# Gated graph network over an adjacency matrix, followed by edge layers

A Trainium2 kernel in raw Bass, and a series of changes to it. Each change is traced through the code, then its result is given.

The kernel makes step tables from the edge list, builds a dense adjacency matrix `adj`, runs five gated recurrent steps on it and then edge layers that gather node rows. In `build_adjacency`, VectorE fills the `dst_hot` and `src_hot` rings with one-hot tiles, TensorE adds 586 matmuls into eight PSUM banks, and ScalarE copies each of the 196 finished bands to `stage`, from which SP moves it into `adj`. Band g lies in bank (g + 1) % 8: `counted` says which matmuls are done, `free` how many banks have been cleared with `zeros`, `staged` how many bands are copied out, and `laid` which `stage` slots have been stored. In `node_stage`, SP loads `dst_rows` into `hot_all` in four chunks, each with its own semaphore `hot_in`. In the first edge pass `turned_hot` waits for a chunk's semaphore and rewrites `hot_all` in place.

## The inputs

The reference program's inputs, by name, type and shape:

~~~text
x: float32 [3125, 128]
src: int32 [50000]
dst: int32 [50000]
edge_weight: float32 [50000]
L0_gnn_W_msg: float32 [128, 128]
L0_gnn_b_msg: float32 [128]
L0_gnn_W_ih: float32 [384, 128]
L0_gnn_W_hh: float32 [384, 128]
L0_gnn_b_ih: float32 [384]
L0_gnn_b_hh: float32 [384]
L1_gnn_We0: float32 [256, 128]
L1_gnn_be0: float32 [128]
L1_gnn_Wn0: float32 [256, 128]
L1_gnn_bn0: float32 [128]
L1_gnn_We1: float32 [384, 128]
L1_gnn_be1: float32 [128]
L1_gnn_Wn1: float32 [256, 128]
L1_gnn_bn1: float32 [128]
L1_gnn_We2: float32 [384, 128]
L1_gnn_be2: float32 [128]
L1_gnn_Wn2: float32 [256, 128]
L1_gnn_bn2: float32 [128]
~~~

## The kernel

This version passes the check below. Parts that the changes do not touch are left out, as marked.

~~~python
from contextlib import ExitStack
import concourse.bass as bass
from concourse import mybir
F32 = mybir.dt.float32
BF16 = mybir.dt.bfloat16
F16 = mybir.dt.float16
I32 = mybir.dt.int32
U32 = mybir.dt.uint32
ALU = mybir.AluOpType
ACT = mybir.ActivationFunctionType
AXIS_X = mybir.AxisListType.X
P = 128
NODES = 3125
EDGES = 50000
D = 128
GRU_STEPS = 5
EPS = 1e-5
WINDOWS = -(-NODES // P)
PADDED = WINDOWS * P
LAST = NODES - (WINDOWS - 1) * P
TILES = -(-EDGES // P)
TCH = 4
SPANS = 8
SPAN = -(-NODES // SPANS)
BAND = P // SPANS
BANDS = -(-NODES // BAND)
BAND_STEPS = EDGES // P + BANDS
HOT_BATCH = 8
BAND_ROOM = -(-BAND_STEPS // HOT_BATCH) * HOT_BATCH
SPAN_MUL, SPAN_SHIFT = 1341, 19
QUAD = 4
QUADS = -(-(EDGES // P + WINDOWS) // QUAD)
STEPS = QUADS * QUAD
HOT_CHUNKS = (0, 8, 32, 64, QUADS)
CHUNK = 512
CHUNKS = -(-NODES // CHUNK)
NO_NODE = 4095
class Marks:
    def __init__(self, sem, base=0):
        self.sem, self.base, self.n = sem, base, 0
    def on(self, ins):
        self.n += 1
        ins.then_inc(self.sem, 1)
        return self.base + self.n
def build(nc, x, xT, src, dst, edge_weight, W_msgT, b_msg, W_ihT, W_hhT, b_ih, b_hh,
          We0, be0, Wn0, bn0, We1, be1, Wn1, bn1, We2, be2, Wn2, bn2, out, debug=None):
    ctx = ExitStack()
    with ctx:
        psum = ctx.enter_context(nc.psum_tensor("psum", [P, 8, CHUNK], F32))
        def sb(name, shape, dt):
            return ctx.enter_context(nc.sbuf_tensor(name, shape, dt))
# ... lines 52 to 59 left out
        dst_rows = nc.dram_tensor("dst_rows", (STEPS * P,), BF16, kind="Internal").ap()
        tables = [nc.dram_tensor(f"{name}_table", (P, STEPS), dt, kind="Internal").ap()
                  for name, dt in (("src", I32), ("dst", F32), ("weight", F32))]
        with ExitStack() as l0:
            def l0_sb(name, shape, dt):
                return l0.enter_context(nc.sbuf_tensor(name, shape, dt))
# ... lines 66 to 97 left out
        def _(sp):
            start = 0
            for i in range(1, len(used) + 1):
                if i == len(used) or used[i] != used[i - 1] + 1:
                    sp.sem_clear(range(used[start], used[i - 1] + 1))
                    start = i
def step_tables(nc, src, dst, edge_weight, l0_inputs, psum, keep, hT, params, dst_rows, tables):
    xT, W_msgT, b_msg, W_ihT, W_hhT, b_ih, b_hh = l0_inputs
    with ExitStack() as ctx:
        def sb(name, shape, dt):
            return ctx.enter_context(nc.sbuf_tensor(name, shape, dt))
        def sem(name):
            return ctx.enter_context(nc.semaphore(name))
        W = WINDOWS
# ... lines 112 to 122 left out
        HALF = BANDS // 2
        OTHERS = W - 1
# ... lines 125 to 155 left out
        @block.gpsimd
        def _(pool):
            nc.gpsimd.memset(raw["dst"][:, TCH - 1, :], int(NO_NODE)).then_inc(padded, 1)
            nc.gpsimd.memset(raw["src"][:, TCH - 1, :], 0).then_inc(padded, 1)
            nc.gpsimd.memset(raw["weight"][:, TCH - 1, :], 0.0).then_inc(padded, 1)
            nc.gpsimd.iota(step_i[:], [[1, BAND_ROOM]], 0, 0).then_inc(iotas, 1)
            nc.gpsimd.iota(lane_i[:], [[0, 1]], 0, 1).then_inc(iotas, 1)
            nc.gpsimd.memset(keep["ones"][:], 1.0).then_inc(iotas, 1)
            nc.gpsimd.iota(keep["span_h"], [[1, SPAN]], 0, 0,
                           allow_small_or_imprecise_dtypes=True).then_inc(iotas, 1)
        def over_banks(bank, n):
            return psum[:, bank:bank + 2, :].rearrange("p b c -> p (b c)")[:, 0:n]
        @block.vector
        def _(dve):
            v = Marks(vec)
            def after(ins):
                dve.wait_ge(vec, v.on(ins))
# ... lines 173 to 209 left out
            v.on(nc.vector.tensor_tensor(keep["band_end"][:], psum[0:1, 0, 4:4 + BANDS],
                                         step_f[0:1, 1:1 + BANDS], ALU.add))
            dve.wait_ge(spread, 1)
            after(nc.vector.scalar_tensor_tensor(out=band_tile[:], in0=over_banks(1, BAND_ROOM), scalar=-1.0,
# ... lines 214 to 240 left out
            v.on(nc.vector.memset(hT[:, NODES:PADDED], 0.0))
            for i, of in enumerate((hT[:, 0:NODES], params["w_msg"][:], params["b_rep"][:])):
                v.on(nc.vector.tensor_reduce(params["largest"][:, i:i + 1], of, AXIS_X, ALU.max,
                                             apply_absolute_value=True))
# ... lines 245 to 252 left out
            v.on(nc.vector.tensor_copy(weight_e[:], psum[:, 6, 0:STEPS]))
            done["tables"] = v.n
            for q in range(TCH):
                n_q = min(P, STEPS - q * P)
# ... lines 257 to 260 left out
        def _(pe):
            ones = keep["ones"]
            def over_tiles(out, lhsT, rhs):
                for q in range(TCH):
                    mm = nc.tensor.matmul(out, lhsT(q), rhs(q), start=(q == 0), stop=(q == TCH - 1))
                return mm
            pe.wait_ge(vec, done["full"])
            pe.wait_ge(iotas, 3)
            for i in range(2):
                over_tiles(psum[0:HALF, 0, i:i + 1], lambda q: full_below[:, q, i * HALF:(i + 1) * HALF],
                           lambda q: ones[:, 0:1])
            over_tiles(psum[0:OTHERS, 0, 2:3], lambda q: full_below[:, q, SPANS - 1:BANDS - 1:SPANS],
                       lambda q: ones[:, 0:1])
            over_tiles(psum[0:1, 0, 4:4 + BANDS], lambda q: ones[:, 0:1],
                       lambda q: full_below[:, q, :]).then_inc(counted, 1)
            pe.wait_ge(vec, done["reached"])
            for b, (a, n) in enumerate(((0, CHUNK), (CHUNK, BAND_ROOM - CHUNK))):
                for i in range(2):
                    mm = nc.tensor.matmul(psum[:, 1 + b, 0:n], ones[0:HALF, :], reached[0:HALF, i, a:a + n],
                                          start=(i == 0), stop=(i == 1))
            mm.then_inc(spread, 1)
            pe.wait_ge(vec, done["reached_w"])
            nc.tensor.matmul(psum[:, 3, 0:STEPS], ones[0:OTHERS, :], reached_w[0:OTHERS, :],
                             start=True, stop=True).then_inc(spread, 1)
            pe.wait_ge(vec, done["pick"])
            for bank, name in ((4, "key"), (6, "place")):
                for b, (a, n) in enumerate(((0, CHUNK), (CHUNK, BAND_ROOM - CHUNK))):
                    mm = over_tiles(psum[:, bank + b, 0:n], lambda q: rows[name][:, q, :],
                                    lambda q: pick[:, q, a:a + n])
                mm.then_inc(picked, 1)
            pe.wait_ge(vec, done["rows"])
            pe.wait_ge(edges_in["weight"], 48)
            for bank, name in ((4, "dst"), (5, "src"), (6, "weight")):
                if bank == 4:
                    pe.wait_ge(vec, done["key"])
                if bank == 6:
                    pe.wait_ge(vec, done["place"])
                over_tiles(psum[:, bank, 0:STEPS], lambda q: rows[name][:, q, :],
                           lambda q: pick_w[:, q, :]).then_inc(picked, 1)
            pe.wait_ge(vec, done["dst_e"])
            for q in range(TCH):
                n = min(P, STEPS - q * P)
                nc.tensor.transpose(psum[0:n, q, 0:P], dst_e[:, q * P:q * P + n],
                                    keep["ident"][:]).then_inc(turned, 1)
        @block.sync
        def _(sp):
            sp.wait_ge(padded, 3)
            for n, dram in (("dst", dst), ("src", src), ("weight", edge_weight)):
                full = dram[0:q_full * P * P].rearrange("(q r p) -> r q p", p=P, r=P)
                sp.dma_start(raw[n][:, 0:q_full, :], full).then_inc(edges_in[n], 16)
                part = dram[q_full * P * P:whole * P].rearrange("(r p) -> r p", p=P)
                sp.dma_start(raw[n][0:q_rows, q_full, :], part).then_inc(edges_in[n], 16)
                tail = dram[whole * P:EDGES].rearrange("(r p) -> r p", r=1)
                sp.dma_start(raw[n][q_rows:q_rows + 1, q_full, 0:rest], tail).then_inc(edges_in[n], 16)
            sp.dma_start(hT[:, 0:NODES], xT).then_inc(loads, 16)
            for name, dram in (("w_msg", W_msgT), ("w_ih", W_ihT), ("w_hh", W_hhT)):
                sp.dma_start(params[name][:], dram).then_inc(loads, 16)
            sp.dma_start(params["b_rep"][:], b_msg.rearrange("(a n) -> a n", a=1)
                         .broadcast_to([P, D])).then_inc(loads, 16)
            for name, dram in (("b_i", b_ih), ("b_h", b_hh)):
                with nc.allow_non_contiguous_dma(reason="384 biases, one a partition"):
                    sp.dma_start(params[name][:], dram.rearrange("(g p) -> p g", p=P)).then_inc(loads, 16)
            sp.wait_ge(vec, done["tables"])
            for name, made in zip(tables, (src_e, dst_e, weight_e)):
                sp.dma_start(name, made[:]).then_inc(tables_out, 16)
            sp.wait_ge(vec, done["dst_t"])
            for q in range(TCH):
                n = min(P, STEPS - q * P)
                sp.dma_start(dst_rows[q * P * P:(q * P + n) * P].rearrange("(r p) -> r p", p=P),
                             dst_t[0:n, q, :]).then_inc(tables_out, 16)
            sp.wait_ge(tables_out, 16 * (TCH + 3))
            sp.wait_ge(loads, 7 * 16)
def build_adjacency(nc, psum, keep, adj):
    with ExitStack() as ctx:
        def sb(name, shape, dt):
            return ctx.enter_context(nc.sbuf_tensor(name, shape, dt))
        def sem(name):
            return ctx.enter_context(nc.semaphore(name))
        MOVES, BATCHES, STAGES, BANKS, AT_ONCE = 16, 3, 6, 8, 14
        span_h, key_h, place_f = keep["span_h"], keep["key_h"], keep["place_f"]
        src_hot = sb("src_hot", [P, MOVES, SPAN], F16)
        dst_hot = sb("dst_hot", [P, BATCHES, HOT_BATCH, P], F16)
        stage = sb("stage", [P, STAGES, SPAN], F16)
        zeros = sb("zeros", [P, SPAN], F32)
        zeroed = sem("zeroed")
        src_on = sem("src_on")
        dst_on = sem("dst_on")
        counted = sem("counted_a")
        free = sem("bank_free")
        staged = sem("staged")
        laid = [sem(f"laid{i}") for i in range(STAGES)]
        block = ctx.enter_context(nc.Block())
        @block.gpsimd
        def _(pool):
            nc.gpsimd.memset(zeros[:], 0.0).then_inc(zeroed, 1)
            pool.wait_ge(zeroed, 1)
            last = (BANDS - 1) % SPANS * BAND + BAND
            nc.gpsimd.memset(adj[last:P, WINDOWS - 1, :], 0.0).then_inc(zeroed, 1)
        @block.vector
        def _(dve):
            for s in range(BAND_STEPS):
                if s % HOT_BATCH == 0:
                    b = s // HOT_BATCH
                    if b >= BATCHES:
                        dve.wait_ge(counted, (b - BATCHES + 1) * HOT_BATCH)
                    nc.vector.tensor_tensor(
                        dst_hot[:, b % BATCHES, :, :],
                        span_h[:, 0:P].unsqueeze(1).broadcast_to([P, HOT_BATCH, P]),
                        key_h[:, s:s + HOT_BATCH].unsqueeze(2).broadcast_to([P, HOT_BATCH, P]),
                        ALU.is_equal).then_inc(dst_on, 1)
                if s >= MOVES:
                    dve.wait_ge(counted, s - MOVES + 1)
                nc.vector.tensor_scalar(src_hot[:, s % MOVES, :], span_h, place_f[:, s:s + 1], None,
                                        ALU.is_equal).then_inc(src_on, 1)
        @block.tensor
        def _(pe):
            for s in range(BAND_STEPS):
                if s % AT_ONCE == 0:
                    n = min(AT_ONCE, BAND_STEPS - s)
                    _, values = nc.values_load_multi_w_load_instructions(
                        keep["band_i"][0:1, s:s + n], engines=(mybir.EngineType.PE,),
                        min_val=1, max_val=BANDS,
                        skip_runtime_bounds_check_because="a band's number is a sum over the bands after the first")
                nth = values[s % AT_ONCE]
                bank = nc.s_assert_within(nth & (BANKS - 1), 0, BANKS - 1,
                                          skip_runtime_bounds_check_because="three bits of the band's number")
                pe.wait_ge(dst_on, s // HOT_BATCH + 1)
                pe.wait_ge(src_on, s + 1)
                pe.wait_ge(free, nth & 255)
                nc.tensor.matmul(psum[:, bass.ds(bank, 1), 0:SPAN],
                                 dst_hot[:, s // HOT_BATCH % BATCHES, s % HOT_BATCH, :],
                                 src_hot[:, s % MOVES, :], start=False, stop=False,
                                 skip_group_check=True).then_inc(counted, 1)
        @block.scalar
        def _(act):
            nc.scalar.preload_act_table(ACT.Copy)
            act.wait_ge(zeroed, 1)
            for b in range(BANKS):
                nc.scalar.copy(psum[:, (b + 1) % BANKS, 0:SPAN], zeros[:]).then_inc(free, 1)
            for g in range(BANDS):
                if g % AT_ONCE == 0:
                    _, ends = nc.values_load_multi_w_load_instructions(
                        keep["band_end"][0:1, g:g + AT_ONCE], engines=(mybir.EngineType.Activation,),
                        min_val=1, max_val=BAND_STEPS)
                act.wait_ge(counted, ends[g % AT_ONCE])
                if g >= STAGES:
                    act.wait_ge(laid[g % STAGES], 16 * (g // STAGES))
                nc.scalar.copy(stage[:, g % STAGES, :], psum[:, (g + 1) % BANKS, 0:SPAN]).then_inc(staged, 1)
                if 1 <= g <= BANDS - BANKS:
                    act.wait_ge(staged, g)
                    nc.scalar.copy(psum[:, g % BANKS, 0:SPAN], zeros[:]).then_inc(free, 1)
        @block.sync
        def _(sp):
            for g in range(BANDS):
                a = g % SPANS * BAND
                sp.wait_ge(staged, g + 1)
                sp.dma_start(adj[a:a + BAND, g // SPANS, :].rearrange("d (a b) -> d a b", a=SPANS),
                             stage[:, g % STAGES, :]).then_inc(laid[g % STAGES], 16)
            for i in range(STAGES):
                sp.wait_ge(laid[i], 16 * len(range(i, BANDS, STAGES)))
            sp.wait_ge(zeroed, 2)
def chunk_width(c):
    return min(CHUNK, NODES - c * CHUNK)
def group_tiles(g):
    return range(4 * g, min(4 * g + 4, WINDOWS))
def gated_steps(nc, psum, keep, hT, params, adj):
    with ExitStack() as ctx:
        def sb(name, shape, dt):
            return ctx.enter_context(nc.sbuf_tensor(name, shape, dt))
        def sem(name):
            return ctx.enter_context(nc.semaphore(name))
        parts = sb("parts", [P, WINDOWS, 2, P], F16)
        scaled_m = sb("scaled_m", [P, 2, CHUNK], F32)
        agg = sb("agg", [P, 2, CHUNK], F32)
        r, z, n = (keep["gate_room"][:, i * CHUNK:(i + 1) * CHUNK] for i in range(3))
        b_rz = sb("b_rz", [P, 2], F32)
        of_all = sb("of_all", [3, 1], F32)
        spread3 = sb("spread3", [3, 3], F32)
        limits = sb("limits", [P, 3], F32)
        scales = sb("scales", [P, 2], F32)
        w_msg, w_ih, w_hh, b_rep, b_i, b_h = (
# ... lines 442 to 457 left out
        M_BANKS, AGG_BANK = (0, 1, 2), 3
        R_BANK, Z_BANK, IN_BANK, HN_BANK = 4, 5, 6, 7
        AHEAD = len(M_BANKS)
        EARLY = 5
        EXPONENT, TOP, TWICE = 0x7F800000, float((127 + 127 + 14) << 23), float((127 + 127) << 23)
# ... lines 463 to 465 left out
        def _(dve):
            m = Marks(setup)
            def after(ins):
                dve.wait_ge(setup, m.on(ins))
# ... lines 470 to 489 left out
            def scale(s, g):
                k = len(group_tiles(g))
                dve.wait_ge(messages, s * CHUNKS + g + 1)
                nc.vector.scalar_tensor_tensor(
                    out=scaled_m[:, g % 2, 0:k * P].rearrange("p (t d) -> p t d", d=P),
                    in0=psum[:, M_BANKS[g % AHEAD], 0:k * P].rearrange("p (t d) -> p t d", d=P),
                    scalar=scales[:, 0:1], in1=b_rep[:].unsqueeze(1).broadcast_to([P, k, D]),
                    op0=ALU.mult, op1=ALU.add).then_inc(scaled, 1)
            def split(s, g):
# ... lines 499 to 503 left out
            def split_groups(s, groups):
                if groups[0] or not isinstance(s, int):
                    dve.wait_ge(low, s * CHUNKS + groups[0])
                scale(s, groups[0])
# ... lines 508 to 567 left out
            def sum_chunk(at, cols, n_cols):
                pe.wait_ge(agg_out, at - 1)
                sum_over(cols, n_cols, range(WINDOWS)).then_inc(summed, 1)
# ... lines 571 to 591 left out
            def start_step(s):
                for g in range(AHEAD):
                    make_messages(s, g)
# ... lines 595 to 616 left out
        @block.scalar
        def _(act):
            def split(s, g):
                k = len(group_tiles(g))
                act.wait_ge(scaled, s * CHUNKS + g + 1)
                nc.scalar.activation(parts[:, 4 * g:4 * g + k, 0, :],
                                     scaled_m[:, g % 2, 0:k * P].rearrange("p (t d) -> p t d", d=P),
                                     ACT.Copy).then_inc(high, 1)
            def take_sum(at, slot, n_cols):
                act.wait_ge(summed, at)
                nc.scalar.activation(agg[:, slot, 0:n_cols], psum[:, AGG_BANK, 0:n_cols],
                                     ACT.Copy, scale=scales[:, 1:2]).then_inc(agg_out, 1)
            def gate(at, n_cols):
                act.wait_ge(gates, at)
                act.wait_ge(h_new, at + CHUNKS - 1)
                nc.scalar.activation(r[:, 0:n_cols], psum[:, R_BANK, 0:n_cols], ACT.Sigmoid,
                                     bias=b_rz[:, 0:1]).then_inc(r_on, 1)
                nc.scalar.activation(z[:, 0:n_cols], psum[:, Z_BANK, 0:n_cols], ACT.Sigmoid,
                                     bias=b_rz[:, 1:2]).then_inc(z_on, 1)
                act.wait_ge(n_pre, at)
                nc.scalar.activation(n[:, 0:n_cols], n[:, 0:n_cols], ACT.Tanh,
                                     bias=b_i[:, 2:3]).then_inc(n_on, 1)
            nc.scalar.preload_act_table(ACT.Sigmoid)
            act.wait_ge(setup, at["scales"])
            def step(s, last):
                first = s * CHUNKS
# ... lines 643 to 666 left out
def add_and_norm(nc, tag, v, base, result, psum, keep, hT):
    with ExitStack() as ctx:
        def sb(name, shape, dt):
            return ctx.enter_context(nc.sbuf_tensor(name + tag, shape, dt))
        def sem(name):
            return ctx.enter_context(nc.semaphore(name + tag))
        BATCHES = (range(0, 1), range(1, 3), range(3, 5), range(5, 7))
# ... lines 674 to 687 left out
        def tiles(batch):
            return range(group_tiles(batch[0])[0], group_tiles(batch[-1])[-1] + 1)
# ... lines 690 to 697 left out
        def _(sp):
            if base is not None:
                for b, batch in enumerate(BATCHES):
                    for to, dram in parts(base, batch):
                        if b == len(BATCHES) - 1:
                            sp.wait_ge(cleared, 1)
                        sp.dma_start(to, dram).then_inc(base_in[b], 16)
            if result is not None:
                n = 0
                for batch in BATCHES:
                    sp.wait_ge(scaled, tiles(batch)[-1] + 1)
                    for rows, dram in parts(result, batch):
                        sp.dma_start(dram, rows).then_inc(stored, 16)
                        n += 16
                sp.wait_ge(stored, n)
        @block.tensor
        def _(pe):
            for g in range(CHUNKS):
                for i, t in enumerate(group_tiles(g)):
                    mm = nc.tensor.transpose(psum[:, g, i * P:(i + 1) * P], hT[:, t * P:(t + 1) * P],
                                             keep["ident"][:])
                mm.then_inc(turned, 1)
            if result is None:
                for g in range(CHUNKS):
                    pe.wait_ge(scaled, group_tiles(g)[-1] + 1)
                    for i, t in enumerate(group_tiles(g)):
                        mm = nc.tensor.transpose(psum[:, g, i * P:(i + 1) * P], v[:, t, :],
                                                 keep["ident"][:])
                    mm.then_inc(back, 1)
        @block.vector
        def _(dve):
            m = Marks(vec)
            if base is not None:
                nc.vector.memset(v[:, full, :], 0.0).then_inc(cleared, 1)
            for b, batch in enumerate(BATCHES):
                if base is not None:
                    dve.wait_ge(base_in[b], 16 * len(list(parts(base, batch))))
                for g in batch:
                    k = len(group_tiles(g))
                    v_g = v[:, 4 * g:4 * g + k, :]
                    dve.wait_ge(turned, g + 1)
                    dve.wait_ge(vec, m.on(nc.vector.tensor_tensor(
                        v_g, psum[:, g, 0:k * P].rearrange("p (t d) -> p t d", d=D), v_g, ALU.add)))
                    for t in group_tiles(g):
                        m.on(nc.vector.bn_stats(stats[:, t, :], v[:, t, :]))
                dve.wait_ge(vec, m.n)
                for t in tiles(batch):
                    m.on(nc.vector.bn_aggr(moments[:, t, :], stats[:, t, :]))
                dve.wait_ge(vec, m.n)
                ts = slice(tiles(batch)[0], tiles(batch)[-1] + 1)
                at[b] = m.on(nc.vector.tensor_scalar(spread[:, ts], moments[:, ts, 1], EPS, None, ALU.add))
            for b, batch in enumerate(BATCHES):
                ts = slice(tiles(batch)[0], tiles(batch)[-1] + 1)
                dve.wait_ge(rooted, b + 1)
                dve.wait_ge(vec, m.on(nc.vector.reciprocal(spread[:, ts], spread[:, ts])))
                for t in tiles(batch):
                    nc.vector.tensor_scalar(v[:, t, :], v[:, t, :], moments[:, t, 0:1], spread[:, t:t + 1],
                                            ALU.subtract, ALU.mult).then_inc(scaled, 1)
        @block.scalar
        def _(act):
            nc.scalar.preload_act_table(ACT.Sqrt)
            for b, batch in enumerate(BATCHES):
                ts = slice(tiles(batch)[0], tiles(batch)[-1] + 1)
                act.wait_ge(vec, at[b])
                nc.scalar.activation(spread[:, ts], spread[:, ts], ACT.Sqrt).then_inc(rooted, 1)
            if result is None:
                for g in range(CHUNKS):
                    n = chunk_width(g)
                    act.wait_ge(back, g + 1)
                    nc.scalar.activation(hT[:, g * CHUNK:g * CHUNK + n], psum[:, g, 0:n],
                                         ACT.Copy).then_inc(back_out, 1)
def edge_layers(nc, weights, psum, keep, hT, dst_rows, tables, debug):
    with ExitStack() as ctx:
        def sb(name, shape, dt):
            return ctx.enter_context(nc.sbuf_tensor(name, shape, dt))
        t = {
# ... lines 774 to 777 left out
            "src_i": sb("src_i", [P, STEPS], I32),
            "hot_all": sb("hot_all", [P, STEPS * P], BF16),
        }
        t["hot_in"] = [ctx.enter_context(nc.semaphore(f"hot_in{i}")) for i in range(len(HOT_CHUNKS) - 1)]
        for name, shape in (("w_n", [P, 2, D]), ("b_n", [P, 1]), ("w_ab", [P, 2 * D]), ("b_rep_e", [P, D])):
            t[name] = sb(name, shape, F32)
        p_dram = nc.dram_tensor("p_dram", (NODES, D), F32, kind="Internal").ap()
        e_dram = [nc.dram_tensor(f"e{i}_dram", (QUADS, P, QUAD * P), F32, kind="Internal").ap()
                  for i in range(2)]
        first_loads = weight_loads(t, None, weights[0][0:2])
        node_stage(nc, "_first", False, True, psum, hT, t, p_dram, first_loads, tables, dst_rows)
        for l, (We, be, Wn, bn) in enumerate(weights):
            more = l + 1 < len(weights)
            clear_semaphores(nc)
# ... lines 792 to 797 left out
def weight_loads(t, update, products):
    loads = []
    if update is not None:
        Wn, bn = update
        loads += [(t["w_n"][:], Wn.rearrange("(h p) d -> p h d", p=P)),
                  (t["b_n"][:], bn.rearrange("(p a) -> p a", a=1))]
    if products is not None:
        We, be = products
        loads += [(t["w_ab"][:, 0:D], We[0:D, :]), (t["w_ab"][:, D:2 * D], We[D:2 * D, :]),
                  (t["b_rep_e"][:], be.rearrange("(a n) -> a n", a=1).broadcast_to([P, D]))]
    return loads
def node_stage(nc, tag, update, products, psum, hT, t, p_dram, loads=(), tables=None,
               dst_rows=None):
    with ExitStack() as ctx:
        def sb(name, shape, dt):
            return ctx.enter_context(nc.sbuf_tensor(name + tag, shape, dt))
        def sem(name):
            return ctx.enter_context(nc.semaphore(name + tag))
        p_sb = sb("p_sb", [P, WINDOWS, D], F32)
        residue = sb("residue_q", [P, 2, 2, D], F32)
        w_in = sem("weights_in")
        updated = sem("updated")
        x_on = sem("x_on")
        product = sem("product")
        p_out = sem("p_out")
        high, mid = sem("q_high"), sem("q_mid")
        resid, low = sem("q_resid"), sem("q_low")
        stored = sem("p_stored")
        tabs = sem("tabs_in")
        made = sem("made")
        pairs = [range(a, min(a + 2, WINDOWS)) for a in range(0, WINDOWS, 2)] if products else []
        N = len(pairs)
        q_parts = t["q_parts"]
        P_BANKS, U_BANKS = 6, 2
        def bank(i, half):
            k = len(pairs[i])
            return psum[:, i % P_BANKS, 0:k * 2 * D].rearrange("p (k h d) -> p k h d", k=k, h=2)[:, :, half, :]
        def load_hot(sp, i):
            a, b = HOT_CHUNKS[i] * QUAD * P, HOT_CHUNKS[i + 1] * QUAD * P
            sp.dma_start(t["hot_all"][:, a:b], dst_rows[a:b].rearrange("(a n) -> a n", a=1)
                         .broadcast_to([P, b - a])).then_inc(t["hot_in"][i], 16)
        block = ctx.enter_context(nc.Block())
        @block.sync
        def _(sp):
            for to, dram in loads:
                sp.dma_start(to, dram).then_inc(w_in, 16)
            if tables is not None:
                for i, to in enumerate((t["src_i"], t["dst_loc"], t["weight"])):
                    sp.dma_start(to[:], tables[i]).then_inc(tabs, 16)
                load_hot(sp, 0)
            if products:
                starts = (0, 4, 7, 10, N - 1)
                for a, b in zip(starts, starts[1:]):
                    sp.wait_ge(p_out, b)
                    sp.dma_start(p_dram[a * 2 * P:b * 2 * P, :].rearrange("(t p) d -> p t d", p=P),
                                 p_sb[:, a * 2:b * 2, :]).then_inc(stored, 16)
                sp.wait_ge(p_out, N)
                sp.dma_start(p_dram[(WINDOWS - 1) * P:NODES, :],
                             p_sb[0:LAST, WINDOWS - 1, :]).then_inc(stored, 16)
                if tables is not None:
                    for i in range(1, len(HOT_CHUNKS) - 1):
                        load_hot(sp, i)
                sp.wait_ge(stored, 16 * len(starts))
        @block.gpsimd
        def _(pool):
            if products:
                if update:
                    pool.wait_ge(updated, CHUNKS)
                nc.gpsimd.memset(t["agg_t"][:], 0.0).then_inc(made, 1)
            if tables is not None:
                pool.wait_ge(tabs, 48)
        @block.tensor
        def _(pe):
            def new_x(c):
                n = chunk_width(c)
                o = psum[:, P_BANKS + c % U_BANKS, 0:n]
                if c >= U_BANKS:
                    pe.wait_ge(x_on, c - U_BANKS + 1)
                nc.tensor.matmul(o, t["w_n"][:, 0, :], hT[:, c * CHUNK:c * CHUNK + n],
                                 start=True, stop=False)
                nc.tensor.matmul(o, t["w_n"][:, 1, :], t["agg_t"][:, c * CHUNK:c * CHUNK + n],
                                 start=False, stop=True).then_inc(updated, 1)
            if loads:
                pe.wait_ge(w_in, 16 * len(loads))
            if update:
                for c in range(CHUNKS if not products else U_BANKS):
                    new_x(c)
            for i, pair in enumerate(pairs):
                if update:
                    pe.wait_ge(x_on, i // 2 + 1)
                if i >= P_BANKS:
                    pe.wait_ge(p_out, i - P_BANKS + 1)
                    pe.wait_ge(resid, i - P_BANKS + 1)
                for k, w in enumerate(pair):
                    mm = nc.tensor.matmul(psum[:, i % P_BANKS, k * 2 * D:(k + 1) * 2 * D],
                                          hT[:, w * P:(w + 1) * P], t["w_ab"][:], start=True, stop=True)
                mm.then_inc(product, 1)
                if update and i % 2 == 0 and i // 2 + U_BANKS < CHUNKS:
                    new_x(i // 2 + U_BANKS)
        @block.scalar
        def _(act):
            def take_x(c):
                n = chunk_width(c)
                act.wait_ge(updated, c + 1)
                nc.scalar.activation(hT[:, c * CHUNK:c * CHUNK + n], psum[:, P_BANKS + c % U_BANKS, 0:n],
                                     ACT.Relu, bias=t["b_n"][:, 0:1]).then_inc(x_on, 1)
            def second_part(i):
                a, k = pairs[i][0], len(pairs[i])
                act.wait_ge(resid, i + 1)
                nc.scalar.activation(q_parts[:, a:a + k, 1, :], residue[:, i % 2, 0:k, :],
                                     ACT.Copy).then_inc(mid, 1)
            if update:
                for c in range(CHUNKS if not products else U_BANKS):
                    take_x(c)
            for i, pair in enumerate(pairs):
                a, k = pair[0], len(pair)
                act.wait_ge(product, i + 1)
                nc.scalar.activation(q_parts[:, a:a + k, 0, :], bank(i, 1), ACT.Copy).then_inc(high, 1)
                if update and i % 2 == 0 and i // 2 + U_BANKS < CHUNKS:
                    take_x(i // 2 + U_BANKS)
                if i >= 1:
                    second_part(i - 1)
            if pairs:
                second_part(N - 1)
        @block.vector
        def _(dve):
            def third_part(i):
                a, k = pairs[i][0], len(pairs[i])
                dve.wait_ge(mid, i + 1)
                nc.vector.tensor_tensor(q_parts[:, a:a + k, 2, :], residue[:, i % 2, 0:k, :],
                                        q_parts[:, a:a + k, 1, :], ALU.subtract).then_inc(low, 1)
            if loads:
                dve.wait_ge(w_in, 16 * len(loads))
            for i, pair in enumerate(pairs):
                a, k = pair[0], len(pair)
                dve.wait_ge(high, i + 1)
                if i >= 2:
                    dve.wait_ge(low, i - 1)
                nc.vector.tensor_tensor(residue[:, i % 2, 0:k, :], bank(i, 1), q_parts[:, a:a + k, 0, :],
                                        ALU.subtract).then_inc(resid, 1)
                nc.vector.tensor_tensor(p_sb[:, a:a + k, :], bank(i, 0),
                                        t["b_rep_e"][:].unsqueeze(1).broadcast_to([P, k, D]),
                                        ALU.add).then_inc(p_out, 1)
                if i >= 1:
                    third_part(i - 1)
            if pairs:
                third_part(N - 1)
def edge_pass(nc, tag, Wc, psum, keep, t, is_first, p_dram, e_before, e_after, next_loads):
    with ExitStack() as ctx:
        def sb(name, shape, dt):
            return ctx.enter_context(nc.sbuf_tensor(name + tag, shape, dt))
        def sem(name):
            return ctx.enter_context(nc.semaphore(name + tag))
        WIDE = QUAD * P
        ROWS, BEFORE, AFTER = 8, 4, 3
        AT_ONCE = 4
# ... lines 954 to 956 left out
        after = sb("after", [P, AFTER, WIDE], F32)
        hot_w = sb("hot_w", [P, 2, QUAD, P], F32)
        hot_all = t["hot_all"]
        w_in = sem("w_in")
        rows_in = [sem(f"rows{j}") for j in range(ROWS)]
# ... lines 962 to 973 left out
        E_BANKS, T_BANKS, A_BANKS = (0, 1, 2), (3, 4), (5, 6, 7)
        def windows_of(q, engine):
            n = min(AT_ONCE, QUADS - q) * QUAD
            _, windows = nc.values_load_multi_w_load_instructions(
                keep["win_i"][0:1, q * QUAD:q * QUAD + n], engines=(engine,), min_val=0, max_val=WINDOWS - 1,
                skip_runtime_bounds_check_because="every step's window is a sum of at most one window's number")
            return windows
        block = ctx.enter_context(nc.Block())
        @block.gpsimd
        def _(pool):
            for q in range(QUADS):
                if q >= ROWS:
                    pool.wait_ge(summed, q - ROWS + 1)
                for m in range(QUAD):
                    s = q * QUAD + m
                    nc.gpsimd.indirect_dma_start(
                        out=rows[:, q % ROWS, m * D:(m + 1) * D], out_offset=None, in_=p_dram,
                        in_offset=bass.IndirectOffsetOnAxis(ap=t["src_i"][:, s:s + 1].bitcast(U32), axis=0),
                    ).then_inc(rows_in[q % ROWS], 16)
        @block.sync
        def _(sp):
            if e_before is not None:
                sp.dma_start(w_c[:], Wc).then_inc(w_in, 16)
            def load_before(q):
                sp.dma_start(before[:, q % BEFORE, :], e_before[q]).then_inc(before_in[q % BEFORE], 16)
            if e_before is not None:
                for q in range(BEFORE):
                    load_before(q)
            for to, dram in next_loads:
                sp.dma_start(to, dram).then_inc(next_in, 16)
            for q in range(QUADS):
                if e_before is not None and q + BEFORE < QUADS:
                    sp.wait_ge(spread, q + 1)
                    load_before(q + BEFORE)
                if e_after is not None:
                    sp.wait_ge(after_on, q + 1)
                    sp.dma_start(e_after[q], after[:, q % AFTER, :]).then_inc(stored[q % AFTER], 16)
            sp.wait_ge(next_in, 16 * len(next_loads))
            if e_after is not None:
                for j in range(AFTER):
                    sp.wait_ge(stored[j], 16 * len(range(j, QUADS, AFTER)))
        @block.tensor
        def _(pe):
# ... lines 1017 to 1036 left out
            def turn_and_sum(q):
                e = rows[:, q % ROWS, :]
                pe.wait_ge(e_on, q + 1)
                if e_after is not None:
# ... lines 1041 to 1045 left out
                    mm.then_inc(e_turned, 1)
                pe.wait_ge(hot_on, (q + 1) * QUAD)
                if q >= len(A_BANKS):
                    pe.wait_ge(agg_on, (q - len(A_BANKS) + 1) * QUAD)
                for m in range(QUAD):
                    mm = nc.tensor.matmul(psum[:, A_BANKS[q % len(A_BANKS)], m * P:(m + 1) * P],
# ... lines 1052 to 1062 left out
        @block.scalar
        def _(act):
            nc.scalar.preload_act_table(ACT.Relu)
            def relu(q):
                e = rows[:, q % ROWS, :]
                act.wait_ge(added, q + 1)
                nc.scalar.activation(e, e, ACT.Relu).then_inc(e_on, 1)
            def take(q):
                act.wait_ge(e_turned, q + 1)
                if q >= AFTER:
                    act.wait_ge(stored[q % AFTER], 16 * (q // AFTER))
                nc.scalar.activation(after[:, q % AFTER, :], psum[:, T_BANKS[q % len(T_BANKS)], 0:WIDE],
                                     ACT.Copy).then_inc(after_on, 1)
            for q in range(QUADS):
                relu(q)
                if e_after is not None and q >= 1:
                    take(q - 1)
            if e_after is not None:
                take(QUADS - 1)
        @block.vector
        def _(dve):
            def turned_hot(q):
                if q in HOT_CHUNKS:
                    dve.wait_ge(t["hot_in"][HOT_CHUNKS.index(q)], 16)
                hot = hot_all[:, q * WIDE:(q + 1) * WIDE]
                nc.vector.tensor_scalar(hot, hot, keep["lane_f"][:, 0:1], None, ALU.is_equal
                                        ).then_inc(hot_t_on, 1)
            def weighted_hot(q, m):
                s = q * QUAD + m
                nc.vector.tensor_scalar(hot_w[:, q % 2, m, :], keep["col_f"][:], t["dst_loc"][:, s:s + 1],
                                        t["weight"][:, s:s + 1], ALU.is_equal, ALU.mult).then_inc(hot_on, 1)
            def add(q):
                row = rows[:, q % ROWS, :]
                dve.wait_ge(spread, q + 1)
                dve.wait_ge(rows_in[q % ROWS], 16 * QUAD * (q // ROWS + 1))
                nc.vector.tensor_tensor(row, psum[:, E_BANKS[q % len(E_BANKS)], 0:WIDE], row,
                                        ALU.add).then_inc(added, 1)
            def gather_up(q, m, window):
                if q or m:
                    dve.wait_ge(agg_on, q * QUAD + m)
                a = t["agg_t"][:, bass.ds(window * P, P)]
                nc.vector.tensor_tensor(a, psum[:, A_BANKS[q % len(A_BANKS)], m * P:(m + 1) * P], a,
                                        ALU.add).then_inc(agg_on, 1)
            if is_first:
                turned_hot(0)
                turned_hot(1)
            for q in range(2):
                for m in range(QUAD):
                    weighted_hot(q, m)
            for q in range(QUADS):
                add(q)
                if is_first and q + 2 < QUADS:
                    turned_hot(q + 2)
                if q >= 1:
                    if (q - 1) % AT_ONCE == 0:
                        windows = windows_of(q - 1, mybir.EngineType.DVE)
                    dve.wait_ge(summed, q)
                    for m in range(QUAD):
                        gather_up(q - 1, m, windows[(q - 1) % AT_ONCE * QUAD + m])
                        if q + 1 < QUADS:
                            weighted_hot(q + 1, m)
            dve.wait_ge(summed, QUADS)
            for m in range(QUAD):
                gather_up(QUADS - 1, m, windows[(QUADS - 1) % AT_ONCE * QUAD + m])
_INS = ["x", "src", "dst", "edge_weight", "L0_gnn_W_msg", "L0_gnn_b_msg", "L0_gnn_W_ih", "L0_gnn_W_hh",
# ... lines 1128 to 1130 left out
_TRANSPOSED = ("L0_gnn_W_msg", "L0_gnn_W_ih", "L0_gnn_W_hh")
def kernel(**inputs):
# ... lines 1133 to 1143 left out
    for name, a in laid:
        arrays[f"in_{name}"] = a
        args.append(nc.dram_tensor(f"in_{name}", a.shape, mybir.dt.from_np(a.dtype),
                                   kind="ExternalInput").ap())
    out = nc.dram_tensor("out", (NODES, D), F32, kind="ExternalOutput").ap()
# ... lines 1149 to 1152 left out
~~~

## The check

Each version is built for the chip and then run in the instruction-level simulator with its race detector on. The run must end, and the outputs must be finite and agree with the reference within bounds. A version can fail by a data race (a PSUM bank conflict among them), a semaphore race, a deadlock, NaN or inf, wrong values, a read of memory that it has not written, or a refusal by the build. The simulator fills memory that was never written with NaN and refuses most reads of bytes that still belong to an earlier tile.

## Change 1, to the kernel above

~~~diff
--- before.py
+++ after.py
@@ -336,7 +336,7 @@
             return ctx.enter_context(nc.sbuf_tensor(name, shape, dt))
         def sem(name):
             return ctx.enter_context(nc.semaphore(name))
-        MOVES, BATCHES, STAGES, BANKS, AT_ONCE = 16, 3, 6, 8, 14
+        MOVES, BATCHES, STAGES, BANKS, AT_ONCE = 8, 2, 4, 8, 14
         span_h, key_h, place_f = keep["span_h"], keep["key_h"], keep["place_f"]
         src_hot = sb("src_hot", [P, MOVES, SPAN], F16)
         dst_hot = sb("dst_hot", [P, BATCHES, HOT_BATCH, P], F16)
@@ -353,7 +353,6 @@
         @block.gpsimd
         def _(pool):
             nc.gpsimd.memset(zeros[:], 0.0).then_inc(zeroed, 1)
-            pool.wait_ge(zeroed, 1)
             last = (BANDS - 1) % SPANS * BAND + BAND
             nc.gpsimd.memset(adj[last:P, WINDOWS - 1, :], 0.0).then_inc(zeroed, 1)
         @block.vector
@@ -396,7 +395,7 @@
             nc.scalar.preload_act_table(ACT.Copy)
             act.wait_ge(zeroed, 1)
             for b in range(BANKS):
-                nc.scalar.copy(psum[:, (b + 1) % BANKS, 0:SPAN], zeros[:]).then_inc(free, 1)
+                nc.scalar.copy(psum[:, b, 0:SPAN], zeros[:]).then_inc(free, 1)
             for g in range(BANDS):
                 if g % AT_ONCE == 0:
                     _, ends = nc.values_load_multi_w_load_instructions(
@@ -406,9 +405,8 @@
                 if g >= STAGES:
                     act.wait_ge(laid[g % STAGES], 16 * (g // STAGES))
                 nc.scalar.copy(stage[:, g % STAGES, :], psum[:, (g + 1) % BANKS, 0:SPAN]).then_inc(staged, 1)
-                if 1 <= g <= BANDS - BANKS:
-                    act.wait_ge(staged, g)
-                    nc.scalar.copy(psum[:, g % BANKS, 0:SPAN], zeros[:]).then_inc(free, 1)
+                if g + BANKS < BANDS:
+                    nc.scalar.copy(psum[:, (g + 1) % BANKS, 0:SPAN], zeros[:]).then_inc(free, 1)
         @block.sync
         def _(sp):
             for g in range(BANDS):
@@ -832,10 +830,6 @@
         def bank(i, half):
             k = len(pairs[i])
             return psum[:, i % P_BANKS, 0:k * 2 * D].rearrange("p (k h d) -> p k h d", k=k, h=2)[:, :, half, :]
-        def load_hot(sp, i):
-            a, b = HOT_CHUNKS[i] * QUAD * P, HOT_CHUNKS[i + 1] * QUAD * P
-            sp.dma_start(t["hot_all"][:, a:b], dst_rows[a:b].rearrange("(a n) -> a n", a=1)
-                         .broadcast_to([P, b - a])).then_inc(t["hot_in"][i], 16)
         block = ctx.enter_context(nc.Block())
         @block.sync
         def _(sp):
@@ -844,7 +838,10 @@
             if tables is not None:
                 for i, to in enumerate((t["src_i"], t["dst_loc"], t["weight"])):
                     sp.dma_start(to[:], tables[i]).then_inc(tabs, 16)
-                load_hot(sp, 0)
+                for i, (a, b) in enumerate(zip(HOT_CHUNKS, HOT_CHUNKS[1:])):
+                    a, b = a * QUAD * P, b * QUAD * P
+                    sp.dma_start(t["hot_all"][:, a:b], dst_rows[a:b].rearrange("(a n) -> a n", a=1)
+                                 .broadcast_to([P, b - a])).then_inc(t["hot_in"][i], 16)
             if products:
                 starts = (0, 4, 7, 10, N - 1)
                 for a, b in zip(starts, starts[1:]):
@@ -854,9 +851,6 @@
                 sp.wait_ge(p_out, N)
                 sp.dma_start(p_dram[(WINDOWS - 1) * P:NODES, :],
                              p_sb[0:LAST, WINDOWS - 1, :]).then_inc(stored, 16)
-                if tables is not None:
-                    for i in range(1, len(HOT_CHUNKS) - 1):
-                        load_hot(sp, i)
                 sp.wait_ge(stored, 16 * len(starts))
         @block.gpsimd
         def _(pool):
~~~

The change shortens the `src_hot`, `dst_hot` and `stage` rings, removes GpSimd's wait between its two memsets, clears PSUM banks in another order and without the `staged` wait, and issues all `hot_all` loads early through an inline loop. Two things are to be checked: whether each value of `free` admits a matmul only to a cleared bank, and whether `zeroed` at 1 means that `zeros` is written.

PE waits on `pe.wait_ge(free, nth & 255)` and writes bank `nth & (BANKS - 1)`. The first band has `nth` 1, so it needs `free` at 1 and writes bank 1. The clears now take `psum[:, b, 0:SPAN]` from b = 0, so `free` at 1 covers bank 0 only. That is a fault. The clear after each copy to `stage` is another, since it no longer waits for that copy's read.

Both memsets raise `zeroed`, and Pool now issues the second with no wait for the first. `zeros` spans 128 partitions; `last` is 3 * 16 + 16 = 64, so the second memset writes partitions 64 to 127. The Trainium skill's GPSIMD page states that consecutive Pool instructions are no barrier between Q7 cores, each of which serves its own 16 of an instruction's partitions. Counted from each memset's first partition, partition 64 falls to core 4 in the first memset and to core 0 in the second, so two cores can write the same partitions at once. This hazard is met first: ScalarE clears nothing until `act.wait_ge(zeroed, 1)`.

Verdict: it fails with a data race.

Result: the version failed with a data race.

~~~text
RaceCondition: Serialization hazard (Pool instruction with Q7 core 4 writing SBUF partitions 64-79 then Pool instruction with Q7 core 0 writing SBUF partitions 64-79): the earlier instruction is Pool instruction #13 and engine Pool is only synchronized with Pool instructions through #12 when the current instruction issues; two Q7 cores both reading, or both writing, the same 16 SBUF partitions at the same time can corrupt data and hang the Pool engine (seen on trn2 hardware). Make the Pool engine wait for the earlier instruction's completion before it issues the current one.
Earlier instruction:
I-252 :  PL Memset out=[dt.float32@zeros_set:[[391, 128], [1, 391]]] mode=Const constant=0  update:S[zeroed]++1
Current instruction:
[cut]
~~~

## Change 2, to the kernel above

~~~diff
--- before.py
+++ after.py
@@ -336,7 +336,7 @@
             return ctx.enter_context(nc.sbuf_tensor(name, shape, dt))
         def sem(name):
             return ctx.enter_context(nc.semaphore(name))
-        MOVES, BATCHES, STAGES, BANKS, AT_ONCE = 16, 3, 6, 8, 14
+        MOVES, BATCHES, STAGES, BANKS, AT_ONCE = 8, 2, 4, 8, 14
         span_h, key_h, place_f = keep["span_h"], keep["key_h"], keep["place_f"]
         src_hot = sb("src_hot", [P, MOVES, SPAN], F16)
         dst_hot = sb("dst_hot", [P, BATCHES, HOT_BATCH, P], F16)
@@ -406,9 +406,8 @@
                 if g >= STAGES:
                     act.wait_ge(laid[g % STAGES], 16 * (g // STAGES))
                 nc.scalar.copy(stage[:, g % STAGES, :], psum[:, (g + 1) % BANKS, 0:SPAN]).then_inc(staged, 1)
-                if 1 <= g <= BANDS - BANKS:
-                    act.wait_ge(staged, g)
-                    nc.scalar.copy(psum[:, g % BANKS, 0:SPAN], zeros[:]).then_inc(free, 1)
+                if g + BANKS < BANDS:
+                    nc.scalar.copy(psum[:, (g + 1) % BANKS, 0:SPAN], zeros[:]).then_inc(free, 1)
         @block.sync
         def _(sp):
             for g in range(BANDS):
@@ -832,10 +831,6 @@
         def bank(i, half):
             k = len(pairs[i])
             return psum[:, i % P_BANKS, 0:k * 2 * D].rearrange("p (k h d) -> p k h d", k=k, h=2)[:, :, half, :]
-        def load_hot(sp, i):
-            a, b = HOT_CHUNKS[i] * QUAD * P, HOT_CHUNKS[i + 1] * QUAD * P
-            sp.dma_start(t["hot_all"][:, a:b], dst_rows[a:b].rearrange("(a n) -> a n", a=1)
-                         .broadcast_to([P, b - a])).then_inc(t["hot_in"][i], 16)
         block = ctx.enter_context(nc.Block())
         @block.sync
         def _(sp):
@@ -844,7 +839,10 @@
             if tables is not None:
                 for i, to in enumerate((t["src_i"], t["dst_loc"], t["weight"])):
                     sp.dma_start(to[:], tables[i]).then_inc(tabs, 16)
-                load_hot(sp, 0)
+                for i, (a, b) in enumerate(zip(HOT_CHUNKS, HOT_CHUNKS[1:])):
+                    a, b = a * QUAD * P, b * QUAD * P
+                    sp.dma_start(t["hot_all"][:, a:b], dst_rows[a:b].rearrange("(a n) -> a n", a=1)
+                                 .broadcast_to([P, b - a])).then_inc(t["hot_in"][i], 16)
             if products:
                 starts = (0, 4, 7, 10, N - 1)
                 for a, b in zip(starts, starts[1:]):
@@ -854,9 +852,6 @@
                 sp.wait_ge(p_out, N)
                 sp.dma_start(p_dram[(WINDOWS - 1) * P:NODES, :],
                              p_sb[0:LAST, WINDOWS - 1, :]).then_inc(stored, 16)
-                if tables is not None:
-                    for i in range(1, len(HOT_CHUNKS) - 1):
-                        load_hot(sp, i)
                 sp.wait_ge(stored, 16 * len(starts))
         @block.gpsimd
         def _(pool):
~~~

The change shortens the three rings in `build_adjacency`, clears each bank right after its copy to `stage` without a wait on `staged`, and replaces `load_hot` with an early inline loop. Two things are to be checked: whether the bank's copy into `stage` has finished reading before the clear writes that bank, and whether `dst_rows` is complete before all four loads into `hot_all` are issued.

`nc.scalar.copy(stage[:, g % STAGES, :], psum[:, (g + 1) % BANKS, 0:SPAN])` reads a bank, and for g below 188 the next copy writes `zeros` over the same bank. At g = 0 both name bank 1. The waits on `counted` and `laid` stand ahead of the read. The copy announces the end of its read on `staged`, and ScalarE does not wait on it here. The Trainium skill's ScalarE page states that back-to-back ACTIVATEs overlap by about 93 ns, so a place later in the queue does not prove that the earlier instruction is done. The write to bank 1 is unordered against the read.

The three tables and the four pieces of `dst_rows` raise `tables_out` to 7 * 16 = 112, and SP passes `sp.wait_ge(tables_out, 16 * (TCH + 3))` at the end of `step_tables`. SP also issues the `hot_all` loads, so their source is complete. That place holds, and the race stands in the first clear that follows a copy to `stage`.

Verdict: it fails with a data race.

Result: the version failed with a data race.

~~~text
RaceCondition: Single-core race (core 0)
WRITE(psum) without proper synchronization with prior op READ(psum) which is Activation instruction #9, but this WRITE is only synchronized with Activation instructions through #1.
Prior Instruction I-11127 : ACT TensorCopy wait:S[counted_a]>=R[Activation_tmp_load_band_end_10999] out=[dt.float16@stage_set:[[1564, 128], [1, 391]]] in=[dt.float32@psum_set+512:[[4096, 128], [1, 391]]]  update:S[staged]++1
Current Instruction I-11128 : ACT TensorCopy out=[dt.float32@psum_set+512:[[4096, 128], [1, 391]]] in=[dt.float32@zeros_set:[[391, 128], [1, 391]]]  update:S[bank_free]++1
~~~

## Change 3, to the kernel above

~~~diff
--- before.py
+++ after.py
@@ -336,7 +336,7 @@
             return ctx.enter_context(nc.sbuf_tensor(name, shape, dt))
         def sem(name):
             return ctx.enter_context(nc.semaphore(name))
-        MOVES, BATCHES, STAGES, BANKS, AT_ONCE = 16, 3, 6, 8, 14
+        MOVES, BATCHES, STAGES, BANKS, AT_ONCE = 8, 2, 4, 8, 14
         span_h, key_h, place_f = keep["span_h"], keep["key_h"], keep["place_f"]
         src_hot = sb("src_hot", [P, MOVES, SPAN], F16)
         dst_hot = sb("dst_hot", [P, BATCHES, HOT_BATCH, P], F16)
@@ -406,9 +406,9 @@
                 if g >= STAGES:
                     act.wait_ge(laid[g % STAGES], 16 * (g // STAGES))
                 nc.scalar.copy(stage[:, g % STAGES, :], psum[:, (g + 1) % BANKS, 0:SPAN]).then_inc(staged, 1)
-                if 1 <= g <= BANDS - BANKS:
-                    act.wait_ge(staged, g)
-                    nc.scalar.copy(psum[:, g % BANKS, 0:SPAN], zeros[:]).then_inc(free, 1)
+                if g + BANKS < BANDS:
+                    act.wait_ge(staged, g + 1)
+                    nc.scalar.copy(psum[:, (g + 1) % BANKS, 0:SPAN], zeros[:]).then_inc(free, 1)
         @block.sync
         def _(sp):
             for g in range(BANDS):
@@ -854,9 +854,6 @@
                 sp.wait_ge(p_out, N)
                 sp.dma_start(p_dram[(WINDOWS - 1) * P:NODES, :],
                              p_sb[0:LAST, WINDOWS - 1, :]).then_inc(stored, 16)
-                if tables is not None:
-                    for i in range(1, len(HOT_CHUNKS) - 1):
-                        load_hot(sp, i)
                 sp.wait_ge(stored, 16 * len(starts))
         @block.gpsimd
         def _(pool):
~~~

The change shortens the three rings in `build_adjacency`, clears each bank in the iteration that copies it to `stage`, behind a wait on `staged`, and removes the later `load_hot` calls. Two things are to be checked: whether each `free` count still matches the bank that the next band takes, and whether every `hot_in` semaphore that `turned_hot` waits on is raised by a load.

The eight clears at the start raise `free` to 8 over banks 1 to 7 and then 0. Iteration g then clears bank (g + 1) % 8 and raises `free` to g + 9. Band g + 8 has `nth` g + 9, waits for that count and takes the same bank. The 188 iterations bring `free` to 196, the largest `nth`. The `free` counts match.

`load_hot` raises `t["hot_in"][i]`, and the one call left is `load_hot(sp, 0)`. `turned_hot(q)` waits on `hot_in` at q = 0, 8, 32 and 64. VectorE calls `turned_hot(q + 2)` after `add(q)`, so after `add(6)` it waits for `hot_in[1]` at 16, where the value is 0. `added` then stands at 7. ScalarE's `relu(7)` needs 8, PE's `turn_and_sum(7)` needs `e_on` at 8 and has 7, and Pool's gather for q = 15 waits on `summed` behind that sum. SP's program in `edge_pass` holds no load of `hot_all`. Every engine waits behind VectorE, and VectorE waits on a semaphore that no load raises.

Verdict: it deadlocks.

Result: the version deadlocked.

~~~text
DeadlockException: Deadlock detected!
simulate(): machine quiescent with 7 timeline(s) still parked — deadlock:
  The program has branches, so an instruction said to be still to come may never run.
  Core 0: DVE is stuck at I-29896 (TensorScalarPtr, kernel.py:1085): hot_in1 (Sem150) is 0 and must be >= 16. Nothing found on this core adds to it.
  Core 0: PL is stuck at I-16667 (RegisterMove, just before kernel.py:986): summed_e_0 (Sem189) is 7 and must be >= 8. PE I-19003 (Matmult, kernel.py:1048) would add 1, but comes 33 instructions after I-73073, where PE is stuck; 96 more instructions would add to it.
[cut]
~~~

## Change 4, to the kernel above

~~~diff
--- before.py
+++ after.py
@@ -406,9 +406,9 @@
                 if g >= STAGES:
                     act.wait_ge(laid[g % STAGES], 16 * (g // STAGES))
                 nc.scalar.copy(stage[:, g % STAGES, :], psum[:, (g + 1) % BANKS, 0:SPAN]).then_inc(staged, 1)
-                if 1 <= g <= BANDS - BANKS:
-                    act.wait_ge(staged, g)
-                    nc.scalar.copy(psum[:, g % BANKS, 0:SPAN], zeros[:]).then_inc(free, 1)
+                if g + BANKS < BANDS:
+                    act.wait_ge(staged, g + 1)
+                    nc.scalar.copy(psum[:, (g + 1) % BANKS, 0:SPAN], zeros[:]).then_inc(free, 1)
         @block.sync
         def _(sp):
             for g in range(BANDS):
~~~

The change moves the clearing of each PSUM bank in `build_adjacency` into the iteration that copies that bank to `stage`, behind a wait for `staged` at `g + 1`. Two things are to be checked: whether the `staged` wait orders the bank's read before the clear that overwrites it, and whether each value of `free` still names the bank that the waiting matmul writes.

Iteration g issues one copy into `stage` with `.then_inc(staged, 1)`, so g + 1 such copies have been issued when ScalarE reaches `act.wait_ge(staged, g + 1)`. The count can reach g + 1 only if all of them have completed, the one just issued included. That copy is the reader of bank (g + 1) % 8, and the clear of that bank stands after the wait. The read is therefore over before the write. The copy raises the count without help from the clear, so the wait is always met.

The first eight clears cover banks 1 to 7 and 0 and give `free` 8. The clear of iteration g gives g + 9. PE computes the bank as `nth & (BANKS - 1)` and waits for `free` at `nth`; `nth` g + 9 names bank (g + 1) % 8, the one just cleared. With `g + BANKS < BANDS`, g runs from 0 to 187, so 8 + 188 = 196 increments meet the largest wait. Both the count and the bank agree for every band.

Verdict: it passes the check.

Result: the version passed the check.

## Change 5, to the kernel above

~~~diff
--- before.py
+++ after.py
@@ -844,7 +844,10 @@
             if tables is not None:
                 for i, to in enumerate((t["src_i"], t["dst_loc"], t["weight"])):
                     sp.dma_start(to[:], tables[i]).then_inc(tabs, 16)
-                load_hot(sp, 0)
+                for i, (a, b) in enumerate(zip(HOT_CHUNKS, HOT_CHUNKS[1:])):
+                    a, b = a * QUAD * P, b * QUAD * P
+                    sp.dma_start(t["hot_all"][:, a:b], dst_rows[a:b].rearrange("(a n) -> a n", a=1)
+                                 .broadcast_to([P, b - a])).then_inc(t["hot_in"][i], 16)
             if products:
                 starts = (0, 4, 7, 10, N - 1)
                 for a, b in zip(starts, starts[1:]):
@@ -854,9 +857,6 @@
                 sp.wait_ge(p_out, N)
                 sp.dma_start(p_dram[(WINDOWS - 1) * P:NODES, :],
                              p_sb[0:LAST, WINDOWS - 1, :]).then_inc(stored, 16)
-                if tables is not None:
-                    for i in range(1, len(HOT_CHUNKS) - 1):
-                        load_hot(sp, i)
                 sp.wait_ge(stored, 16 * len(starts))
         @block.gpsimd
         def _(pool):
~~~

The change issues all four loads of `hot_all` from an inline loop before the `p_dram` stores, in place of one early `load_hot` call and three late ones. Two things are to be checked: whether the loop covers the same ranges and raises each `hot_in` semaphore once, and whether `dst_rows` is complete and `hot_all` is free of other accesses when the earlier loads run.

`zip(HOT_CHUNKS, HOT_CHUNKS[1:])` yields (0, 8), (8, 32), (32, 64) and (64, 104). Times `QUAD * P` = 512, the bounds are 0, 4096, 16384, 32768 and 53248, and 53248 is `STEPS * P`, the width of `hot_all`. Each i raises `t["hot_in"][i]` by 16 once, and `node_stage` no longer calls `load_hot`. `turned_hot` waits for 16 at q = 0, 8, 32 and 64, one load for each wait.

`dst_rows` is written by four stores in `step_tables`; with the three tables they raise `tables_out` by 7 * 16 = 112. SP waits for `16 * (TCH + 3)` = 112 there before it goes on, and SP issues the loads, so the source is complete. In `node_stage` nothing but these loads touches `hot_all`, and their column ranges are disjoint. The in-place rewrite in `turned_hot` stands behind the semaphore of its own chunk, so the order in which the four loads finish does not matter.

Verdict: it passes the check.

Result: the version passed the check.

## Change 6, on top of change 4

~~~diff
--- before.py
+++ after.py
@@ -407,7 +407,6 @@
                     act.wait_ge(laid[g % STAGES], 16 * (g // STAGES))
                 nc.scalar.copy(stage[:, g % STAGES, :], psum[:, (g + 1) % BANKS, 0:SPAN]).then_inc(staged, 1)
                 if g + BANKS < BANDS:
-                    act.wait_ge(staged, g + 1)
                     nc.scalar.copy(psum[:, (g + 1) % BANKS, 0:SPAN], zeros[:]).then_inc(free, 1)
         @block.sync
         def _(sp):
~~~

The change removes the scalar engine's wait on `staged` between the copy of a PSUM bank into `stage` and the copy of `zeros` into the same bank. Two things are to be checked: whether the first copy's read of the bank is ordered before the second copy's write without that wait, and whether `free` still admits a matmul only after its bank has been read and cleared.

In the version it starts from, iteration g copies bank (g + 1) % 8 to `stage`, waits for `staged` at g + 1, and only then copies `zeros` into that bank. The `staged` increment belongs to the reading copy and fires when that copy completes. With the wait gone, the two copies follow each other on ScalarE with no wait between them. At g = 0 one reads bank 1 and the next writes bank 1. The waits on `counted` and `laid` come before the read and say nothing of its end. Instructions back to back on ScalarE overlap, so a place later in the queue does not prove that the earlier instruction is done. The write is unordered against the read.

`free` still receives 8 + 188 = 196 increments. The clear of iteration g gives g + 9, the value that band g + 8 waits for, and both name bank (g + 1) % 8. Count and bank agree, but the increment comes from a clear that does not wait for its bank's read. The race lies between that clear and the copy before it.

Verdict: it fails with a data race.

Result: the version failed with a data race.

~~~text
RaceCondition: Single-core race (core 0)
WRITE(psum) without proper synchronization with prior op READ(psum) which is Activation instruction #9, but this WRITE is only synchronized with Activation instructions through #1.
Prior Instruction I-11118 : ACT TensorCopy wait:S[counted_a]>=R[Activation_tmp_load_band_end_10990] out=[dt.float16@stage_set:[[2346, 128], [1, 391]]] in=[dt.float32@psum_set+512:[[4096, 128], [1, 391]]]  update:S[staged]++1
Current Instruction I-11119 : ACT TensorCopy out=[dt.float32@psum_set+512:[[4096, 128], [1, 391]]] in=[dt.float32@zeros_set:[[391, 128], [1, 391]]]  update:S[bank_free]++1
~~~

## Change 7, on top of change 5

~~~diff
--- before.py
+++ after.py
@@ -336,7 +336,7 @@
             return ctx.enter_context(nc.sbuf_tensor(name, shape, dt))
         def sem(name):
             return ctx.enter_context(nc.semaphore(name))
-        MOVES, BATCHES, STAGES, BANKS, AT_ONCE = 16, 3, 6, 8, 14
+        MOVES, BATCHES, STAGES, BANKS, AT_ONCE = 8, 2, 4, 8, 14
         span_h, key_h, place_f = keep["span_h"], keep["key_h"], keep["place_f"]
         src_hot = sb("src_hot", [P, MOVES, SPAN], F16)
         dst_hot = sb("dst_hot", [P, BATCHES, HOT_BATCH, P], F16)
@@ -832,10 +832,6 @@
         def bank(i, half):
             k = len(pairs[i])
             return psum[:, i % P_BANKS, 0:k * 2 * D].rearrange("p (k h d) -> p k h d", k=k, h=2)[:, :, half, :]
-        def load_hot(sp, i):
-            a, b = HOT_CHUNKS[i] * QUAD * P, HOT_CHUNKS[i + 1] * QUAD * P
-            sp.dma_start(t["hot_all"][:, a:b], dst_rows[a:b].rearrange("(a n) -> a n", a=1)
-                         .broadcast_to([P, b - a])).then_inc(t["hot_in"][i], 16)
         block = ctx.enter_context(nc.Block())
         @block.sync
         def _(sp):
~~~

The change shortens the `src_hot`, `dst_hot` and `stage` rings to 8, 2 and 4 slots and deletes the `load_hot` definition from `node_stage`. Two things are to be checked: whether the waits on `counted` and `laid` protect every reused slot at the new sizes without a circular wait, and whether no call of `load_hot` remains and each `hot_in` semaphore still has its load.

VectorE writes `src_hot` slot s % 8 after `counted` has reached s - 7, so matmul s - 8, the slot's last reader, is done. Batch b of `dst_hot` waits for (b - 1) * 8, which covers every matmul of batch b - 2. The copy into `stage` slot g % 4 waits for `laid[g % STAGES]` at 16 * (g // 4), the full count of every earlier store from that slot.

Every wait looks backwards. VectorE at step s needs matmuls up to s - 8 only. PE at step s needs tiles up to s and, for `free` at `nth`, a clear in iteration `nth` - 8, which needs the copy of that band, whose `nth` is seven lower. The copy of band g needs the store of band g - 4, and SP issues that store once `staged` is g - 3. No circle closes.

The version it starts from loads all four chunks in the inline loop, which raises `hot_in[0]` to `hot_in[3]` by 16 each. `node_stage`, where `load_hot` is local, holds no call of it, so the deleted definition has no user.

Verdict: it passes the check.

Result: the version passed the check.

## Change 8, on top of change 5

~~~diff
--- before.py
+++ after.py
@@ -336,7 +336,7 @@
             return ctx.enter_context(nc.sbuf_tensor(name, shape, dt))
         def sem(name):
             return ctx.enter_context(nc.semaphore(name))
-        MOVES, BATCHES, STAGES, BANKS, AT_ONCE = 16, 3, 6, 8, 14
+        MOVES, BATCHES, STAGES, BANKS, AT_ONCE = 8, 2, 4, 8, 14
         span_h, key_h, place_f = keep["span_h"], keep["key_h"], keep["place_f"]
         src_hot = sb("src_hot", [P, MOVES, SPAN], F16)
         dst_hot = sb("dst_hot", [P, BATCHES, HOT_BATCH, P], F16)
@@ -406,9 +406,9 @@
                 if g >= STAGES:
                     act.wait_ge(laid[g % STAGES], 16 * (g // STAGES))
                 nc.scalar.copy(stage[:, g % STAGES, :], psum[:, (g + 1) % BANKS, 0:SPAN]).then_inc(staged, 1)
-                if 1 <= g <= BANDS - BANKS:
-                    act.wait_ge(staged, g)
-                    nc.scalar.copy(psum[:, g % BANKS, 0:SPAN], zeros[:]).then_inc(free, 1)
+                if g + BANKS < BANDS:
+                    act.wait_ge(staged, g + 1)
+                    nc.scalar.copy(psum[:, (g + 1) % BANKS, 0:SPAN], zeros[:]).then_inc(free, 1)
         @block.sync
         def _(sp):
             for g in range(BANDS):
~~~

The change shortens the `src_hot`, `dst_hot` and `stage` rings and clears each PSUM bank in the iteration that copies it to `stage`, behind a wait for `staged` at `g + 1`. Two things are to be checked: whether the waits on `counted` and `laid` protect every slot of the shorter rings, and whether each clear follows its bank's read and raises `free` for the right band.

`src_hot` has 8 slots, and step s waits for `counted` at s - 7, so matmul s - 8 has finished with the slot. `dst_hot` has 2, and batch b waits for (b - 1) * 8, the end of batch b - 2. PE indexes both with the same `MOVES` and `BATCHES`. `stage` has 4, and copy g waits for `laid[g % STAGES]` at 16 * (g // 4), so every earlier store from the slot has landed. Each wait names earlier work only: matmul s - 8 lies behind step s, and store g - 4 needs only `staged` at g - 3. No slot is overwritten early and no circle arises.

In iteration g the copy reads bank (g + 1) % 8 and raises `staged` to g + 1; ScalarE waits for that value and then clears the same bank. The read is complete before the write. After the eight first clears this one brings `free` to g + 9. Band g + 8 waits for g + 9 and uses bank (g + 9) % 8, the bank just cleared. With 188 such clears `free` ends at 196, the highest band number.

Verdict: it passes the check.

Result: the version passed the check.

## Change 9, on top of change 5

~~~diff
--- before.py
+++ after.py
@@ -336,7 +336,7 @@
             return ctx.enter_context(nc.sbuf_tensor(name, shape, dt))
         def sem(name):
             return ctx.enter_context(nc.semaphore(name))
-        MOVES, BATCHES, STAGES, BANKS, AT_ONCE = 16, 3, 6, 8, 14
+        MOVES, BATCHES, STAGES, BANKS, AT_ONCE = 8, 2, 4, 8, 14
         span_h, key_h, place_f = keep["span_h"], keep["key_h"], keep["place_f"]
         src_hot = sb("src_hot", [P, MOVES, SPAN], F16)
         dst_hot = sb("dst_hot", [P, BATCHES, HOT_BATCH, P], F16)
@@ -857,6 +857,9 @@
                 sp.wait_ge(p_out, N)
                 sp.dma_start(p_dram[(WINDOWS - 1) * P:NODES, :],
                              p_sb[0:LAST, WINDOWS - 1, :]).then_inc(stored, 16)
+                if tables is not None:
+                    for i in range(1, len(HOT_CHUNKS) - 1):
+                        load_hot(sp, i)
                 sp.wait_ge(stored, 16 * len(starts))
         @block.gpsimd
         def _(pool):
~~~

The change shortens the `src_hot`, `dst_hot` and `stage` rings and adds `load_hot` calls for the later `hot_all` chunks after the `p_dram` stores, keeping the early inline loop. Two things are to be checked: whether the waits on `counted` and `laid` protect every reused slot, and whether `hot_in` at 16 means that no further load will write the chunk that `turned_hot` rewrites.

With 8, 2 and 4 slots, `src_hot` step s waits for `counted` at s - 7, `dst_hot` batch b for (b - 1) * 8, and copy g into `stage` for `laid[g % STAGES]` at 16 * (g // 4). Each covers the last user of its slot. The rings hold.

The inline loop already loads chunk 1, columns 4096 to 16383 of `hot_all`, and raises `hot_in[1]` by 16. `load_hot(sp, 1)` now writes the same columns again. Between the two SP waits on `p_out` only, which VectorE raises, and not on `hot_in[1]`. The Trainium skill's DMA page states that two DMAs through one engine or queue are not ordered, and that the ordering a kernel author has is the completion semaphore. The second write of those columns is unordered against the first.

`turned_hot(8)` also passes at 16 of the 32 that `hot_in[1]` receives, so the late load can put raw numbers back over the rewritten chunk. That fault lies in the edge pass and is met later, since SP issues both loads in `node_stage`.

Verdict: it fails with a data race.

Result: the version failed with a data race.

~~~text
RaceCondition: Single-core race (core 0)
WRITE(hot_all) without proper synchronization with prior op WRITE(hot_all) that updates hot_in1 to 16, but this WRITE only waited on hot_in1 >= 0. Both are SDMA packets (numbered per (queue, engine) ring, over the whole run, in the order their producers registered them): prior is packets on HWDGE queue of SP (qSPDynamicHW) engines 0,1,2,3,4,5,6,7,8,9,10,11,12,13,14,15 (#231 on engine 0); current is packets on HWDGE queue of SP (qSPDynamicHW) engines 0,1,2,3,4,5,6,7,8,9,10,11,12,13,14,15 (#239 on engine 0): same ring (engine 0), but no packet from #231 up to (not including) #239 carries DMB or  [cut]
[cut]
~~~
